# Four graph layers over an adjacency matrix, sparse path with dense fallback

A Trainium2 kernel in Tile, and a series of changes to it. Each change is traced through the code, then its result is given.

`sparse_path` runs four graph layers with `D` of 128 features and `NB` of 22 node blocks of 128 rows, and sets `flag` when its conditions fail, so that `general_path` runs after it. The first stage builds a nonzero pattern in `TOP`, multiplies it on TensorE with the three-part split `UW`, and loads the first 1536 columns of four `resident` row blocks. The next stage walks the column halves in `HALVES`: `half_of` takes each adjacency block from a `resident` tile or from a streamed `ah` tile, while `entries` gathers rows and finds each row's largest values on VectorE. The last two stages gather neighbour rows by index, and finish the attention layer and the message layer. Tile orders accesses by its own waits and slot releases, and `pinned` fixes the order, on each engine, of the instructions passed to it.

## The inputs

The reference program's inputs, by name, type and shape:

~~~text
x: float32 [2708, 128]
adj: float32 [2708, 2708]
L0_gnn_W: float32 [128, 128]
L0_gnn_a: float32 [256, 1]
L1_gnn_W: float32 [128, 128]
L1_gnn_b: float32 [128]
L2_gnn_W: float32 [128, 128]
L2_gnn_a: float32 [64]
L3_gnn_msg_w: float32 [128, 256]
L3_gnn_msg_b: float32 [128]
L3_gnn_upd_w: float32 [128, 256]
L3_gnn_upd_b: float32 [128]
L3_gnn_ln_w: float32 [128]
L3_gnn_ln_b: float32 [128]
~~~

## The kernel

This version passes the check below. Parts that the changes do not touch are left out, as marked.

~~~python
from contextlib import ExitStack
import concourse.bass as bass
import concourse.tile as tile
from concourse import mybir
from concourse._compat import with_exitstack
from concourse.masks import make_identity
F32 = mybir.dt.float32
BF16 = mybir.dt.bfloat16
U16 = mybir.dt.uint16
FP8 = mybir.dt.float8e5
I32 = mybir.dt.int32
U32 = mybir.dt.uint32
AF = mybir.ActivationFunctionType
ALU = mybir.AluOpType
AX = mybir.AxisListType
PSUM = bass.MemoryType.PSUM
DRAM = bass.MemoryType.DRAM
P = 128
BANK = 512
LN_EPS = 1e-5
ALPHA = 0.2
NEG_INF = -9000000000000000.0
MASK = 1e9
LOWEST = -3.4e38
HEADS = 4
SLOTS = 24
CAPS = (21, 13, 12, 11, 11, 10, 10, 9, 9, 9, 8, 8, 8, 7, 7, 6, 6, 6, 5, 5, 4, 2)
TABLE = (("kk", 32), ("lane", 128), ("part", 1), ("lt", 128), ("ident", 128))
def table():
    import numpy as np
    p = np.arange(P)[:, None]
    cols = {
        "kk": np.broadcast_to(np.arange(32), (P, 32)),
        "lane": np.broadcast_to(np.arange(P), (P, P)),
        "part": p,
        "lt": p < np.arange(P),
        "ident": p == np.arange(P),
    }
    return np.concatenate([cols[n].astype(np.float32) for n, _ in TABLE], axis=1)
# ... lines 40 to 64 left out
):
    nc = tc.nc
    N, D = x.shape
    NB = -(-N // P)
    NF = N // P
    NP = NB * P
    NC = -(-N // BANK)
    HD = D // HEADS
    HSCALE = float(HD) ** -0.5
    RESIDENT = 4
    HALVES = (range(0, 3), range(3, NC))
    FIRST = HALVES[0][-1] * BANK + BANK
    def rows(b):
        return min(P, N - b * P)
    def blk(b):
        return slice(b * P, (b + 1) * P)
    const = ctx.enter_context(tc.tile_pool(name="s_const", bufs=1))
    small = ctx.enter_context(tc.tile_pool(name="s_small", bufs=3))
    dram = ctx.enter_context(tc.tile_pool(name="s_dram", bufs=1, space=DRAM))
    W_ = 2 * D + 2 * HEADS + 2
    XD = const.tile([P, NB, W_], F32, name="XD")
    X = XD[:, :, :D]
    XP = XD[:, :, D : W_ - 2]
    H = XP[:, :, :D]
    DD = XD[:, :, W_ - 2 :]
# ... lines 90 to 95 left out
    TAB = const.tile([P, sum(w for _, w in TABLE)], F32, name="TAB")
# ... lines 97 to 102 left out
    def load_row(q, t, src):
        q.dma_start(t, src.partition_broadcast(P))
    W0 = const.tile([P, D], F32, name="W0")
    nc.scalar.dma_start(W0, w0)
    A1 = const.tile([P, D], F32, name="A1")
    load_row(nc.scalar, A1, a0[:D, :].rearrange("d o -> (d o)"))
    DG = const.tile([P, NB], F32, name="DG")
    nc.scalar.dma_start(DG, diag)
    W1 = const.tile([P, D], F32, name="W1")
    nc.gpsimd.dma_start(W1, w1T)
    B1 = const.tile([P, D], F32, name="B1")
    nc.gpsimd.memset(B1, 0.0)
    nc.gpsimd.dma_start(B1[:1, :], b1.partition_broadcast(1))
    W2 = const.tile([P, D + 2 * HEADS], F32, name="W2")
    nc.gpsimd.dma_start(W2[:, :D], w2)
    AJI = const.tile([P, 2 * HEADS], F32, name="AJI")
# ... lines 119 to 123 left out
    WD = const.tile([P, D], F32, name="WD")
    nc.gpsimd.dma_start(WD, msgT[D:, :])
    W3 = const.tile([P, 3 * D], F32, name="W3")
    nc.gpsimd.dma_start(W3[:, :D], msgT[:D, :])
    nc.gpsimd.dma_start(W3[:, 2 * D :], updT[:D, :])
    UB = const.tile([P, D], F32, name="UB")
    nc.gpsimd.dma_start(UB, updT[D:, :])
    BIAS = const.tile([P, 3 * D], F32, name="BIAS")
# ... lines 132 to 134 left out
    LN_W = const.tile([P, D], F32, name="LN_W")
    load_row(nc.gpsimd, LN_W, ln_w)
    LN_B = const.tile([P, D], F32, name="LN_B")
    load_row(nc.gpsimd, LN_B, ln_b)
    LT = const.tile([P, P], F32, name="LT")
    nc.gpsimd.tensor_copy(LT, part["lt"])
    ONES = const.tile([P, P], F32, name="ONES")
    nc.vector.memset(ONES, 1.0)
    LANE = const.tile([P, P], BF16, name="LANE")
    nc.gpsimd.tensor_copy(LANE, part["lane"])
    SUM = const.tile([P, NB], F32, name="SUM")
    HALF = const.tile([P, NB], F32, name="HALF")
    nc.gpsimd.memset(HALF, -0.5)
    FL = const.tile([P, 8], F32, name="FL")
    nc.gpsimd.memset(FL, 0.0)
    V = const.tile([P, NB, SLOTS], F32, name="V")
    nc.gpsimd.memset(V, 0.0)
    LIDX = const.tile([P, NB, SLOTS], U32, name="LIDX")
    PERM = const.tile([P, NB], U32, name="PERM")
    PERMF = const.tile([P, NB], F32, name="PERMF")
    RANK = const.tile([P, NB], U32, name="RANK")
    V_, S_, T_, G_ = nc.vector, nc.scalar, nc.tensor, nc.gpsimd
    newest = {}
    def pinned(i):
        e = i.ins.engine
        if e in newest:
            tc.add_manual_dep(
                i.ins, newest[e].name,
                mybir.DependencyInfo(mybir.DependencyClass.NoSync, mybir.DependencyReason.DATA),
                reason="order",
            )
        newest[e] = i.ins
        return i
    def rsqrt(dst, v, shape, tag, keep=lambda i: i):
        y = small.tile(shape, F32, name=f"rs_y{tag}")
        t = small.tile(shape, F32, name=f"rs_t{tag}")
# ... lines 171 to 178 left out
    def norm_sums(bs):
        n = len(bs)
        mean = small.tile([P, n], F32, name=f"ln_a{n}")
        low = small.tile([P, n], F32, name=f"ln_b{n}")
        var = small.tile([P, n], F32, name=f"ln_v{n}")
        rstd = small.tile([P, n], F32, name=f"ln_r{n}")
        away = small.tile([P, n], F32, name=f"ln_m{n}")
        pinned(G_.tensor_scalar(mean, SUM[:, bs[0] : bs[-1] + 1], -1.0 / D, None, ALU.mult))
        pinned(G_.tensor_scalar(low, mean, float(D) ** -0.5, None, ALU.mult))
        def squares():
            for i, b in enumerate(bs):
                junk = small.tile([P, D], F32, name="squares")
# ... lines 191 to 197 left out
        def norm():
            for i, b in enumerate(bs):
                pinned(S_.activation(
                    X[:, b, :], X[:, b, :], AF.Identity, bias=away[:, i : i + 1],
                    scale=rstd[:, i : i + 1],
                ))
        return squares, norm
    def groups(n):
        return [range(b, min(b + n, NB)) for b in range(0, NB, n)]
    def transposed(blocks, ps, name="tr_ps"):
        t = ps.tile([P, BANK], F32, name=name)
        for i, b in enumerate(blocks):
            nc.tensor.transpose(t[:, blk(i)], b, ident)
        xt = small.tile([P, BANK], F32, name="xt")
        nc.scalar.copy(xt[:, : len(blocks) * P], t[:, : len(blocks) * P])
        return xt
    HAVE = const.tile([P, NB], F32, name="HAVE")
    CNT = const.tile([P, NB], F32, name="CNT")
    stage = ExitStack()
    lists = stage.enter_context(tc.tile_pool(name="s_lists", bufs=1))
    held = stage.enter_context(tc.tile_pool(name="s_held", bufs=1))
    S = lists.tile([P, NP], F32, name="S")
    nc.gpsimd.memset(S[:, N:], 0.0)
    ACC = lists.tile([P, NB, 4], F32, name="ACC")
    UW = lists.tile([P, NB, 4], BF16, name="UW")
    nc.vector.memset(UW[:, :, 3:4], 1.0)
    F4 = lists.tile([P, NB, 4], BF16, name="F4")
    nc.vector.memset(F4[:, :, 3:4], 1.0)
    f = lists.tile([P, NB], F32, name="f")
    resident = {}
    def parts(dst, src, pool, n):
        rest = pool.tile([P, n], F32, name=f"rest{n}")
        nc.vector.tensor_copy(dst[:, :, 0], src)
        nc.vector.tensor_tensor(rest, src, dst[:, :, 0], ALU.subtract)
        nc.vector.tensor_copy(dst[:, :, 1], rest)
        nc.vector.tensor_tensor(rest, rest, dst[:, :, 1], ALU.subtract)
        nc.vector.tensor_copy(dst[:, :, 2], rest)
    incoming = stage.enter_context(tc.tile_pool(name="l_at", bufs=4))
    with (
        tc.tile_pool(name="s1", bufs=1) as one,
        tc.tile_pool(name="s1b", bufs=2) as sb,
        tc.tile_pool(name="s1_ps", bufs=2, space=PSUM) as ps,
        tc.tile_pool(name="s1_w", bufs=1, space=PSUM) as pw,
    ):
        TOP = one.tile([P, NB, NP], FP8, name="TOP")
        nc.vector.memset(TOP.bitcast(F32)[:, :, N // 4 :], 0.0)
        nc.vector.memset(TOP.bitcast(F32)[:, NF, : N // 4], 0.0)
        for bs in groups(4):
            for k in (bs[: NF - bs[0]], bs[NF - bs[0] :]):
                if len(k):
                    r = rows(k[0])
                    nc.sync.dma_start(
                        TOP[:r, k[0] : k[-1] + 1, :N],
                        high[k[0] * P : k[-1] * P + r, :].rearrange("(b p) n -> p b n", p=r),
                    )
        for jb in range(RESIDENT):
            a = resident[jb] = held.tile([P, N], F32, name=f"held{jb}")
            nc.sync.dma_start(a[:, :FIRST], adjT[jb * P : (jb + 1) * P, :FIRST])
        U = one.tile([P, NB], F32, name="U")
        ws = pw.tile([P, NB, 4], F32, name="w_ps")
        def features(bs):
            n = len(bs)
            g = slice(bs[0], bs[-1] + 1)
            xt = transposed([X[:, b, :] for b in bs], ps)
            t = ps.tile([P, 4, D], F32, name="hw_ps")
            for i, b in enumerate(bs):
                nc.tensor.matmul(t[:, i, :], xt[:, blk(i)], W0, start=True, stop=True)
            nc.scalar.copy(H[:, g, :], t[:, :n, :])
            for i, b in enumerate(bs):
                junk = sb.tile([P, D], F32, name="junk")
                nc.vector.scalar_tensor_tensor(
                    junk, t[:, i, :], 1.0, A1, ALU.mult, ALU.mult, accum_out=U[:, b : b + 1]
                )
            parts(UW[:, g, :], U[:, g], sb, n)
        def patterns(bs):
            for jb in bs:
                m = TOP[:, jb, :].bitcast(U16)[:, : N // 2]
                nc.vector.tensor_scalar(m, m, 0x2020, None, ALU.bitwise_and)
                for ib in range(NB):
                    nc.tensor.matmul(
                        ws[:, ib, :], TOP[:, jb, blk(ib)], UW[:, jb, :],
                        start=jb == 0 and ib == 0, stop=jb == NB - 1,
                        skip_group_check=True,
                    )
        todo = groups(4)
        features(todo[0])
        for i, bs in enumerate(todo):
            if i + 1 < len(todo):
                features(todo[i + 1])
            patterns(bs)
        t = ps.tile([P, BANK], F32, name="tr_ps")
        nc.tensor.transpose(t[:, :P], W2[:, :D], ident)
        w2t = sb.tile([P, D], F32, name="w2t")
        nc.scalar.copy(w2t, t[:, :P])
        t = ps.tile([P, 4, D], F32, name="hw_ps")
        nc.tensor.matmul(t[:, 0, : 2 * HEADS], w2t, AJI, start=True, stop=True)
        nc.scalar.copy(W2[:, D:], t[:, 0, : 2 * HEADS])
        e = one.tile([P, NB], F32, name="e")
        nc.vector.tensor_scalar(ACC, ws, 128.0, None, ALU.mult)
        nc.gpsimd.tensor_copy(HAVE, ACC[:, :, 3])
        nc.vector.tensor_reduce(e, ACC[:, :, 0:3], AX.X, ALU.add)
        nc.vector.scalar_tensor_tensor(e, e, ALPHA, e, ALU.mult, ALU.max)
        ends = one.tile([P, 2], F32, name="ends")
# ... lines 301 to 303 left out
        t = ps.tile([P, BANK], F32, name="tr_ps")
        nc.tensor.transpose(t[:2, :P], ends, ident)
        top = one.tile([2, 1], F32, name="top")
        nc.vector.tensor_reduce(top, t[:2, :P], AX.X, ALU.max)
        two = one.tile([2, 2], F32, name="two")
        nc.vector.tensor_scalar(two, ident[:2, :2], top, None, ALU.mult)
        t = ps.tile([P, 4, D], F32, name="hw_ps")[:, 0, :2]
        nc.tensor.matmul(t, ONES[:2, :], two, start=True, stop=True)
        neg = one.tile([P, 2], F32, name="neg")
# ... lines 313 to 315 left out
        span = one.tile([P, 2], F32, name="span")
# ... lines 317 to 320 left out
    def order(ps, nat):
        K = 32
        room = [nat.tile([P, N - 1], F32, name="nat") for _ in range(2)]
        at = [0, 0]
        def space(i, n, dtype):
            words = n if dtype != BF16 else -(-n // 2)
            t = room[i][:, at[i] : at[i] + words]
            at[i] += words
            return t if dtype == F32 else t.bitcast(dtype)[:, :n]
        def table_of(t, k):
            return t.rearrange("p (b k) -> p b k", k=k)
        def compare(t, shape, a, b):
            nc.vector.tensor_tensor(
                t, a.unsqueeze(2).to_broadcast(shape), b.unsqueeze(1).to_broadcast(shape),
                ALU.is_equal,
            )
# ... lines 337 to 354 left out
        t = ps.tile([P, BANK], F32, name="q_ps")[:, :K]
# ... lines 356 to 376 left out
        A = table_of(space(1, NB * P, BF16), P)
# ... lines 378 to 382 left out
        B = space(1, 2 * NB * NB, BF16).rearrange("p (b a k) -> p b a k", a=2, k=NB)
# ... lines 384 to 387 left out
        t = ps.tile([P, BANK], F32, name="q_ps")[:, : 2 * NB]
# ... lines 389 to 400 left out
    def degrees(ps, dinv, bs):
        n = len(bs)
        t = ps.tile([P, BANK], F32, name="q_ps")[:, : 2 * n].rearrange("p (b k) -> p b k", k=2)
        for i, b in enumerate(bs):
            pinned(T_.matmul(t[:, i, :], S[:, blk(b)], ONES[:, :2], start=True, stop=True))
        def rest():
            d1 = small.tile([P, n], F32, name=f"d1{n}")
            pinned(V_.tensor_scalar(d1, t[:, :, 0], 1.0, 1e-30, ALU.add, ALU.max))
            pinned(G_.tensor_tensor(dinv[:, bs[0] : bs[-1] + 1], d1, HALF[:, :n], ALU.pow))
        return rest
    IX = const.tile([P, NB, SLOTS], U32, name="IX")
    nc.gpsimd.memset(IX, 0)
    def entries(nat, junk):
        tiles = {}
        def load(b):
            if b < NB:
                t = tiles[b] = nat.tile([P, N - 1], F32, name="nat")
                pinned(nc.gpsimd.indirect_dma_start(
                    t, None, adjo, bass.IndirectOffsetOnAxis(ap=PERM[:, b : b + 1], axis=0)
                ))
        def firsts(bs):
            g = slice(bs[0], bs[-1] + 1)
            j = small.tile([P, NB], F32, name="jf")[:, g]
            up = small.tile([P, NB], F32, name="up")[:, g]
            pinned(V_.tensor_copy(j, IX[:, g, 0]))
            pinned(V_.tensor_tensor(up, j, PERMF[:, g], ALU.is_ge))
            pinned(V_.tensor_tensor(LIDX[:, g, 0], j, up, ALU.add))
        for b in range(3):
            load(b)
        yield 0.0
        for b in range(NB):
# ... lines 432 to 434 left out
            if pieces == 1:
                pinned(nc.vector.max(V[:, b, 0:8], t))
                yield 1.0
            else:
                c = junk.tile([P, 16 * 8], F32, name="cand")[:, : 8 * pieces]
# ... lines 440 to 448 left out
            for k in range(rounds):
                s = slice(8 * k, 8 * k + 8)
                pinned(nc.vector.max_index(IX[:, b, s], V[:, b, s], t))
                if k == rounds - 1:
                    load(b + 3)
                    if b == 15 or b == NB - 1:
                        firsts(range(0 if b == 15 else 16, b + 1))
                yield 1.0
    dinv = lists.tile([P, NB], F32, name="dinv")
    TA = dram.tile([NP, D + HEADS], F32, name="TA")
    TS = dram.tile([NP, W_], F32, name="TS")
    H2 = lists.tile([P, NB, D], F32, name="H2")
    with (
        tc.tile_pool(name="l_nat", bufs=3) as nat,
        tc.tile_pool(name="l_junk", bufs=1) as junk,
        tc.tile_pool(name="l_s", bufs=2) as sb,
        tc.tile_pool(name="l_acc", bufs=3, space=PSUM) as pa,
        tc.tile_pool(name="l_z", bufs=1, space=PSUM) as pz,
        tc.tile_pool(name="l_t", bufs=2, space=PSUM) as pt,
    ):
        short = junk.tile([P, BANK], F32, name="short")
        nc.gpsimd.memset(short, 0.0)
        signs = [junk.tile([P, 3 * BANK], BF16, name=f"sign{i}") for i in range(2)]
        passes = entries(nat, junk)
        due = [0.0]
        def search(n):
            due[0] += n
            while due[0] > 0.0:
                done = next(passes, None)
                if done is None:
                    break
                due[0] -= done
        def scaled(jb):
            pinned(S_.activation(H[:, jb, :], H[:, jb, :], AF.Copy, scale=f[:, jb : jb + 1]))
        def finish(layer, bs, sT):
            n = len(bs)
            g = slice(bs[0], bs[-1] + 1)
            o = pt.tile([P, BANK], F32, name="o_ps")
# ... lines 487 to 489 left out
            if layer:
                y = sb.tile([P, 4, D], F32, name="y1")
# ... lines 492 to 509 left out
            o = pt.tile([P, BANK], F32, name="o_ps")
# ... lines 511 to 513 left out
            xt = small.tile([P, BANK], F32, name="xt")
            pinned(S_.copy(xt[:, : n * P], o[:, : n * P]))
            yield
            if layer:
                K = D + 2 * HEADS
                ts = []
                for k in range(0, n, 2):
                    m = min(2, n - k)
                    t = pt.tile([P, BANK], F32, name="q_ps")[:, : 2 * K]
# ... lines 523 to 544 left out
            else:
                t = pt.tile([P, BANK], F32, name="q_ps").rearrange("p (b k) -> p b k", k=D)
# ... lines 547 to 555 left out
        def half_of(layer, h, weights, each, end, later):
            half = HALVES[h]
            lo, hi = half[0] * BANK, min(N, (half[-1] + 1) * BANK)
            acc = [pa.tile([P, BANK], F32, name="acc") for _ in half]
# ... lines 560 to 577 left out
            for n, jb in enumerate(turn):
                now = [s for k, s in steps if k <= n]
                for s in now:
                    next(s, None)
                r = rows(jb)
                if jb in resident:
                    a = resident[jb][:, lo:hi]
                else:
                    a = incoming.tile([P, 3 * BANK], F32, name="ah")[:, : hi - lo]
                    nc.sync.dma_start(a[:r], adjT[jb * P : jb * P + r, lo:hi])
                if n < NB - (RESIDENT if h else 1):
                    for i in range(len(half)):
                        product(n, jb, a, i)
                else:
                    last.append((n, jb, a))
                each(n, jb, a, lo, hi)
                for s in now:
                    next(s, None)
            ends, drain = [], []
            def step():
                for s in list(drain):
                    if next(s, 0) == 0 or next(s, 0) == 0:
                        drain.remove(s)
            for i, c in enumerate(half):
# ... lines 602 to 604 left out
                sT = short if w < BANK else sb.tile([P, BANK], F32, name="sT", bufs=3)
# ... lines 606 to 614 left out
        RZ = lists.tile([P, NB], F32, name="RZ")
# ... lines 616 to 618 left out
        for h, half in enumerate(HALVES):
            blocks = range(half[0] * 4, min(NB, half[-1] * 4 + 4))
            z = pz.tile([P, 12, 4], F32, name="z")
            behind, more = [], []
            def pattern(z=z, blocks=blocks, behind=behind):
                n, jb, m = behind.pop()
                r = rows(jb)
                for i in range(len(blocks)):
                    pinned(T_.matmul(
                        z[:, i, :], m[:r, blk(i)], F4[:r, jb, :],
                        start=n == 0 and i == 0, stop=n == NB - 1, skip_group_check=True,
                    ))
            def each0(n, jb, a, lo, hi, h=h, behind=behind, pattern=pattern, more=more):
# ... lines 632 to 634 left out
                m = signs[n % 2]
                if h and n < 2:
                    nc.gpsimd.memset(m[:, hi - lo :], 0.0)
                pinned(S_.activation(m[:r, : hi - lo], a[:r], AF.Sign))
                if behind:
                    pattern()
                behind.append((n, jb, m))
                if h == 0 and n == 0:
                    order(pt, nat)
                    next(passes)
                if jb not in resident:
                    first = jb == RESIDENT
                    s = resident[0][:r, lo:hi] if first else S[:r, lo:hi]
                    pinned(V_.tensor_tensor(S[:r, lo:hi], s, a[:r], ALU.add))
                if h == 0 and n in (9, 11, 13, 15):
                    b = (n - 9) // 2
                    nc.sync.dma_start(
                        resident[b][:, FIRST:], adjT[b * P : (b + 1) * P, FIRST:]
                    )
                b = {9: 1, 13: 2, 17: 3}.get(n, 0) if h == 0 else jb if jb in resident else 0
                if b:
                    pinned(V_.tensor_tensor(
                        S[:, lo:hi], S[:, lo:hi], resident[b][:, lo:hi], ALU.add
                    ))
                if h == 1 and n == 3:
                    more.append(degrees(pt, dinv, range(0, HALVES[1][0] * 4)))
                if h == 1 and n == 4:
                    more.pop()()
                if h or n >= 12:
                    search(0.62)
            def end0(z=z, blocks=blocks, pattern=pattern):
                pattern()
                g = slice(blocks[0], blocks[-1] + 1)
                sums = RZ[:, g]
                nb = len(blocks)
                pinned(V_.tensor_copy(CNT[:, g], z[:, :nb, 3]))
                pinned(V_.tensor_reduce(sums, z[:, :nb, 0:3], AX.X, ALU.add))
                pinned(V_.tensor_scalar(sums, sums, 1e-30, None, ALU.max))
                pinned(V_.reciprocal(sums, sums))
            later = half_of(0, h, H, each0, end0, later)
        for h, half in enumerate(HALVES):
            more = []
            def each1(n, jb, a, lo, hi, h=h, more=more):
                if h == 0 and n == 2:
                    more.append(degrees(pt, dinv, range(HALVES[1][0] * 4, NB)))
                if h == 0 and n == 3:
                    more.pop()()
                search(0.87)
            def end1():
                for _ in passes:
                    pass
            later = half_of(1, h, H2, each1, end1 if h else lambda: None, later)
    stage.close()
    TD = dram.tile([NP, D], F32, name="TD")
    late = ctx.enter_context(tc.tile_pool(name="late", bufs=1))
    OWN = late.tile([P, NB, W_], F32, name="OWN")
    X3 = late.tile([P, NB, D], F32, name="X3")
    with (
        tc.tile_pool(name="l2", bufs=1) as one,
        tc.tile_pool(name="l2b", bufs=2) as sb,
        tc.tile_pool(name="l2_ps", bufs=2, space=PSUM) as ps,
    ):
        sets = (range(0, 6), range(6, 12), range(12, 18), range(18, NB))
        gas = {}
        for k, bs in enumerate(sets):
            ga = gas[k] = one.tile([P, len(bs), D + HEADS], F32, name=f"ga{k}")
# ... lines 701 to 709 left out
        XO = OWN[:, :, :D]
        PO = OWN[:, :, D : 2 * D]
        SJ = OWN[:, :, 2 * D : 2 * D + HEADS]
        SI = OWN[:, :, 2 * D + HEADS : W_ - 2]
        j = one.tile([P, NB, SLOTS - 1], F32, name="jc")
        up = one.tile([P, NB, SLOTS - 1], F32, name="uc")
# ... lines 716 to 720 left out
        WC = one.tile([P, D], F32, name="WC")
        C = one.tile([P, D], F32, name="C")
        pinned(V_.tensor_scalar(C, ident, 1.0 / D, None, ALU.subtract))
        t = ps.tile([P, BANK], F32, name="tr_ps")
        pinned(T_.matmul(t[:, :D], C, WD, start=True, stop=True))
        pinned(S_.copy(WC, t[:, :D]))
        AM = one.tile([P, NB, 2], F32, name="AM")
        pinned(V_.tensor_scalar(AM[:, :, 1], V[:, :, 0], 1.0, MASK, ALU.subtract, ALU.mult))
        E = one.tile([P, NB, 2, HEADS], F32, name="E")
        mid = [None] * len(sets)
        def scaled_scores(k, i):
            g = slice(sets[k][0], sets[k][-1] + 1)
            e = E[:, g, i, :]
            pinned(V_.scalar_tensor_tensor(
                e, e, HSCALE, AM[:, g, i].unsqueeze(2).to_broadcast([P, len(sets[k]), HEADS]),
                ALU.mult, ALU.add,
            ))
        def own_scores(k):
            g = slice(sets[k][0], sets[k][-1] + 1)
            pinned(V_.tensor_scalar(
                AM[:, g, 0], OWN[:, g, W_ - 2], 1.0, MASK, ALU.subtract, ALU.mult
            ))
            pinned(V_.tensor_tensor(E[:, g, 0, :], SJ[:, g], SI[:, g], ALU.add))
            scaled_scores(k, 0)
            pinned(V_.tensor_tensor(XO[:, g], XO[:, g], PO[:, g], ALU.add))
        def shares(k):
# ... lines 747 to 751 left out
            top = sb.tile([P, 6, HEADS], F32, name="top", bufs=3)[:, :n]
# ... lines 753 to 756 left out
            p = sb.tile([P, 6, 2, HEADS], F32, name="p", bufs=3)[:, :n]
# ... lines 758 to 761 left out
        def rows2(k):
# ... lines 763 to 776 left out
            for lo in range(0, n, 4):
                some = bs[lo : lo + 4]
                t = ps.tile([P, BANK], F32, name="tr_ps")
                for i, b in enumerate(some):
                    pinned(T_.transpose(t[:, blk(i)], XO[:, b, :], ident))
                ts.append((lo, len(some), t))
            t = sb.tile([P, 4, 6], F32, name="sums", bufs=4)[:, :, :n]
            pinned(V_.tensor_reduce(t[:, 0], XO[:, g], AX.X, ALU.add))
# ... lines 785 to 787 left out
        def squares(k):
            bs = sets[k]
            ts, t = mid[k]
            for i, b in enumerate(bs):
                junk = small.tile([P, D], F32, name="squares")
                pinned(S_.activation(
                    junk, XO[:, b, :], AF.Square, bias=t[:, 1, i : i + 1], scale=float(D) ** -0.5,
                    accum_out=t[:, 2, i : i + 1],
                ))
            zs = []
            for lo, m, tr in ts:
                xt = small.tile([P, BANK], F32, name="xt")
                pinned(S_.copy(xt[:, : m * P], tr[:, : m * P]))
                z = ps.tile([P, 4, D], F32, name="d_ps", bufs=4)
                for i in range(m):
                    pinned(T_.matmul(z[:, i, :], xt[:, blk(i)], WC, start=True, stop=True))
                zs.append((lo, m, z))
            mid[k] = zs, t
        def roots(k):
            n = len(sets[k])
            zs, t = mid[k]
            pinned(V_.tensor_scalar(t[:, 2], t[:, 2], LN_EPS, None, ALU.add))
            rsqrt(t[:, 3], t[:, 2], [P, n], f"2_{n}", pinned)
            pinned(V_.tensor_tensor(t[:, 0], t[:, 0], t[:, 3], ALU.mult))
        def rows3(k):
            bs = sets[k]
            zs, t = mid[k]
            yd = sb.tile([P, 6, D], F32, name="yd")
# ... lines 816 to 826 left out
        def norm3(k):
            zs, t = mid[k]
            for i, b in enumerate(sets[k]):
                pinned(S_.activation(
                    X3[:, b, :], XO[:, b, :], AF.Identity, bias=t[:, 0, i : i + 1],
                    scale=t[:, 3, i : i + 1],
                ))
# ... lines 834 to 849 left out
    TURN = tuple(range(17)) + (19, 17, 20, 18, 21)
    SETS = ((0, 4), (4, 8), (8, 12), (12, 16), (16, 19), (19, 22))
    with (
        tc.tile_pool(name="l3", bufs=1) as one,
        tc.tile_pool(name="l3_g", bufs=4) as gp,
        tc.tile_pool(name="l3_w", bufs=2) as wp,
        tc.tile_pool(name="l3_o", bufs=3) as op,
        tc.tile_pool(name="l3_s", bufs=3) as sb,
        tc.tile_pool(name="l3_ps", bufs=2, space=PSUM) as ps,
    ):
        X3B = one.tile([P, NB, D], F32, name="X3B")
        pinned(V_.tensor_tensor(W3[:, D : 2 * D], W3[:, :D], WD, ALU.add))
        pinned(V_.tensor_tensor(X3B, X3, LN_B.unsqueeze(1).to_broadcast([P, NB, D]), ALU.add))
        def conditions():
            has = one.tile([P, NB, SLOTS], F32, name="has")
            pinned(V_.tensor_scalar(has, V, 0.0, None, ALU.is_gt))
            count = one.tile([P, NB], F32, name="count")
# ... lines 867 to 870 left out
            odd = one.tile([P, NB], F32, name="odd")
            pinned(V_.tensor_tensor(odd, CNT, HAVE, ALU.not_equal))
            pinned(V_.tensor_reduce(FL[:, 2:3], odd, AX.X, ALU.max))
            same = one.tile([P, NB, SLOTS - 1], F32, name="same")
# ... lines 875 to 877 left out
            gap = one.tile([P, NB], F32, name="gap")
# ... lines 879 to 883 left out
            lim = one.tile([P, 2], F32, name="lim")
# ... lines 885 to 889 left out
            worst = one.tile([P, 1], F32, name="worst")
            pinned(V_.tensor_reduce(worst, FL, AX.X, ALU.max))
            t = ps.tile([P, P], F32, name="xT_ps")
# ... lines 893 to 897 left out
        def product(t, parts):
            for n, (a, b) in enumerate(parts):
                pinned(T_.matmul(t, a, b, start=n == 0, stop=n == len(parts) - 1))
        def gathers(k):
            b = TURN[k]
            n = CAPS[b]
            G = Gs[k] = gp.tile([P, CAPS[0], D], F32, name="G")
            for s in range(n):
                pinned(G_.indirect_dma_start(
                    G[:, s, :], None, TD,
                    bass.IndirectOffsetOnAxis(ap=LIDX[:, b, s : s + 1], axis=0),
                ))
        def terms(k):
            t = ps.tile([P, P], F32, name="xT_ps")
            pinned(T_.transpose(t, X3[:, TURN[k], :], ident))
            xT = sb.tile([P, P], F32, name="xT")
            pinned(S_.copy(xT, t))
            m = ps.tile([P, 2 * D], F32, name="sd_ps")
            product(m, ((ONES, BIAS[:, : 2 * D]), (xT, W3[:, : 2 * D])))
            mids[k] = m, xT
        def diagonals(k):
            b = TURN[k]
            n = CAPS[b]
            W = Ws[k] = wp.tile([P, CAPS[0] + 1, P], F32, name="W")
            for s in range(n):
                pinned(S_.activation(W[:, s, :], ident, AF.Copy, scale=V[:, b, s : s + 1]))
            pinned(S_.activation(W[:, n, :], ident, AF.Copy, scale=OWN[:, b, W_ - 2 : W_ - 1]))
        def messages(k):
            n = CAPS[TURN[k]]
            G, m = Gs.pop(k), mids[k][0]
            M = Ms[k] = wp.tile([P, CAPS[0] + 1, D], F32, name="M")
            s_ = m[:, :D].unsqueeze(1).to_broadcast([P, n, D])
            pinned(V_.tensor_tensor(M[:, :n, :], G[:, :n, :], s_, ALU.add))
            pinned(S_.activation(M[:, n, :], m[:, D : 2 * D], AF.Gelu))
            pinned(S_.activation(M[:, :n, :], M[:, :n, :], AF.Gelu))
        def update(k):
# ... lines 934 to 936 left out
            t = ps.tile([P, P], F32, name="aT_ps")
            product(t, [(M[:, s, :], W[:, s, :]) for s in (n, *range(n))])
            aT = sb.tile([P, P], F32, name="aT")
            pinned(S_.copy(aT, t))
            t = ps.tile([P, D], F32, name="f_ps")
            product(t, ((ONES, BIAS[:, 2 * D :]), (xT, W3[:, 2 * D :]), (aT, UB)))
            if not j:
                ys[i] = op.tile([P, 4, D], F32, name="yo")
                sums[i] = op.tile([P, 4, 2], F32, name="mv")
            pinned(S_.activation(ys[i][:, j, :], t, AF.Gelu))
        def stats(dst, src):
            st = small.tile([P, 6], F32, name="bn_s3")
            pinned(V_.bn_stats(st, src))
            pinned(V_.bn_aggr(dst, st))
        def added(k):
            i, j = place[k]
            h = ys[i][:, j, :]
            pinned(V_.tensor_tensor(h, h, X3[:, TURN[k], :], ALU.add))
            stats(sums[i][:, j, :], h)
        def norms(i):
# ... lines 957 to 959 left out
            def inverse():
                v = small.tile([P, n], F32, name=f"l3_v{n}")
                pinned(V_.tensor_scalar(v, mv[:, :n, 1], LN_EPS, None, ALU.add))
                r = small.tile([P, n], F32, name=f"l3_r{n}")
                rsqrt(r, v, [P, n], f"3_{n}", pinned)
                return r
            r = inverse()
            for j in range(n):
# ... lines 968 to 971 left out
                pinned(V_.scalar_tensor_tensor(
                    h, h, r[:, j : j + 1], X3B[:, TURN[lo + j], :], ALU.mult, ALU.add
                ))
            for j in range(n):
# ... lines 976 to 1033 left out
):
    nc = tc.nc
    N, D = x.shape
    NB = -(-N // P)
    NF = N // P
    NC = -(-N // BANK)
    HD = D // HEADS
    HSCALE = float(HD) ** -0.5
    def rows(b):
        return min(P, N - b * P)
    def cols(c):
        return slice(c * BANK, min(N, (c + 1) * BANK))
    const = ctx.enter_context(tc.tile_pool(name="const", bufs=1))
    small = ctx.enter_context(tc.tile_pool(name="small", bufs=4))
    dram = ctx.enter_context(tc.tile_pool(name="scratch", bufs=1, space=DRAM))
    ident = const.tile([P, P], F32, name="ident")
    make_identity(nc, ident)
    X = const.tile([P, NB, D], F32, name="X")
    XT = const.tile([P, N], F32, name="XT")
    H = const.tile([P, NB, D], F32, name="H")
    def load_weight(src, name):
        t = const.tile(list(src.shape), F32, name=name)
        nc.sync.dma_start(t, src)
        return t
    def load_row(src, name):
        t = const.tile([P, D], F32, name=name)
        nc.sync.dma_start(t, src.partition_broadcast(P))
        return t
# ... lines 1062 to 1065 left out
    A0 = const.tile([D, 2], F32, name="A0")
# ... lines 1067 to 1070 left out
    MA = load_weight(msgT[:D, :], "MA")
    MB = load_weight(msgT[D:, :], "MB")
    UA = load_weight(updT[:D, :], "UA")
    UB = load_weight(updT[D:, :], "UB")
    B1 = load_row(b1, "B1")
    MSG_B = load_row(msg_b, "MSG_B")
    UPD_B = load_row(upd_b, "UPD_B")
    LN_W = load_row(ln_w, "LN_W")
    LN_B = load_row(ln_b, "LN_B")
    MV = const.tile([P, NB, 2], F32, name="MV")
    nc.gpsimd.memset(MV, 1.0)
    deg = const.tile([P, NB], F32, name="deg")
    nc.gpsimd.memset(deg, 1.0)
    def inverse_sqrt(dst, v, shape):
        s = small.tile(shape, F32, name="isq_s")
        nc.scalar.activation(s, v, AF.Sqrt)
        q = small.tile(shape, F32, name="isq_q")
        nc.vector.reciprocal(q, s)
        nc.vector.tensor_tensor(q, q, v, ALU.mult)
        nc.vector.tensor_tensor(q, q, s, ALU.add)
        nc.vector.tensor_scalar(q, q, 0.5, None, ALU.mult)
        nc.vector.reciprocal(dst, q)
    def row_stats(Y, b):
        r = rows(b)
        st = small.tile([P, 6], F32, name="bn_st")
        nc.vector.bn_stats(st[:r], Y[:r, b, :])
        nc.vector.bn_aggr(MV[:r, b, :], st[:r])
    def normalise(Y):
        v = small.tile([P, NB], F32, name="ln_v")
        nc.vector.tensor_scalar(v, MV[:, :, 1], LN_EPS, None, ALU.add)
        rstd = small.tile([P, NB], F32, name="ln_r")
        inverse_sqrt(rstd, v, [P, NB])
        for b in range(NB):
            r = rows(b)
            nc.vector.tensor_scalar(
                Y[:r, b, :], Y[:r, b, :], MV[:r, b, 0:1], rstd[:r, b : b + 1],
                ALU.subtract, ALU.mult,
            )
    def transpose_blocks(dst, src, ps):
        for b0 in range(0, NB, 4):
            n = min(N, (b0 + 4) * P) - b0 * P
            t = ps.tile([P, BANK], F32, name="tr_ps")
            for b in range(b0, min(b0 + 4, NB)):
                r = rows(b)
                o = (b - b0) * P
                nc.tensor.transpose(t[:, o : o + r], src[:r, b, :], ident[:r, :r])
            nc.scalar.copy(dst[:, b0 * P : b0 * P + n], t[:, :n])
    def project(b, w, ps, name="pj_ps"):
        r = rows(b)
        t = ps.tile([P, w.shape[1]], F32, name=name)
        nc.tensor.matmul(t[:r], XT[:, b * P : b * P + r], w, start=True, stop=True)
        return t
    def project_T(dst, w, ps):
        m = w.shape[1]
        for c in range(NC):
            k = cols(c)
            t = ps.tile([P, BANK], F32, name="pt_ps")
            nc.tensor.matmul(t[:m, : k.stop - k.start], w, XT[:, k], start=True, stop=True)
            nc.scalar.copy(dst[:, k], t[:m, : k.stop - k.start])
    def transpose_weights(dst, src, r, ps):
        for g, b0 in enumerate(range(0, NB, 4)):
            bs = range(b0, min(b0 + 4, NB))
            t = ps.tile([P, 4, P], F32, name="tw_ps")
# ... lines 1134 to 1145 left out
    e_rows = dram.tile([2, N], F32, name="e_rows")
    U = const.tile([P, NB, 3], F32, name="U")
    with (
        tc.tile_pool(name="l0a", bufs=1) as sb,
        tc.tile_pool(name="l0a_ps", bufs=2, space=PSUM) as ps,
    ):
        transpose_blocks(XT, X, ps)
        hwT = sb.tile([P, N], F32, name="hwT")
        project_T(hwT, W0, ps)
        for b in range(NB):
# ... lines 1156 to 1158 left out
            u = ps.tile([P, 2], F32, name="u_ps")
# ... lines 1160 to 1162 left out
    with (
        tc.tile_pool(name="l0b", bufs=3) as sb,
        tc.tile_pool(name="l0b_ps", bufs=1, space=PSUM) as ps,
    ):
        acc = ps.tile([2, NC * BANK], F32, name="e_ps")
        for b in range(NB):
            r = rows(b)
            at = sb.tile([P, N], F32, name="at")
            nc.sync.dma_start(at[:r], adjT[b * P : b * P + r, :])
            pos = sb.tile([P, N], F32, name="pos")
            nc.vector.tensor_scalar(pos[:r], at[:r], 0.0, None, ALU.is_gt)
            neg = sb.tile([P, N], F32, name="neg")
# ... lines 1175 to 1182 left out
        e = sb.tile([2, N], F32, name="e")
        nc.vector.tensor_copy(e, acc[:, :N])
        lr = sb.tile([2, N], F32, name="lr")
        nc.vector.scalar_tensor_tensor(lr, e, ALPHA, e, ALU.mult, ALU.max)
        nc.sync.dma_start(e_rows, lr)
    with (
        tc.tile_pool(name="l0c_e", bufs=1) as eb,
        tc.tile_pool(name="l0c", bufs=2) as sb,
        tc.tile_pool(name="l0c_t", bufs=3, space=PSUM) as ps,
        tc.tile_pool(name="l0c_o", bufs=2, space=PSUM) as pso,
    ):
        ep = eb.tile([P, N], F32, name="ep")
        nc.sync.dma_start(ep, e_rows[0, :].partition_broadcast(P))
        em = eb.tile([P, N], F32, name="em")
        nc.sync.dma_start(em, e_rows[1, :].partition_broadcast(P))
        for b in range(NB):
            r = rows(b)
            a = sb.tile([P, N], F32, name="a")
            nc.sync.dma_start(a[:r], adj[b * P : b * P + r, :])
            sc = sb.tile([P, N], F32, name="sc")
            nc.vector.scalar_tensor_tensor(sc[:r], a[:r], 0.0, ep[:r], ALU.is_gt, ALU.mult)
            t = sb.tile([P, N], F32, name="t")
            nc.vector.scalar_tensor_tensor(t[:r], a[:r], 0.0, em[:r], ALU.is_lt, ALU.mult)
            nc.gpsimd.tensor_tensor(sc[:r], sc[:r], t[:r], ALU.add)
            none = sb.tile([P, N], F32, name="none")
            nc.vector.tensor_scalar(none[:r], a[:r], 0.0, NEG_INF, ALU.is_equal, ALU.mult)
            top = small.tile([P, 1], F32, name="top")
# ... lines 1210 to 1213 left out
            total = small.tile([P, 1], F32, name="total")
# ... lines 1215 to 1217 left out
            pt = sb.tile([P, NB, P], F32, name="pt")
            transpose_weights(pt, a, r, ps)
            o = pso.tile([P, D], F32, name="o")
# ... lines 1221 to 1231 left out
    dinv = const.tile([P, NB], F32, name="dinv")
    with (
        tc.tile_pool(name="l1", bufs=3) as sb,
        tc.tile_pool(name="l1s", bufs=1) as one,
    ):
        d1 = one.tile([P, NB], F32, name="d1")
# ... lines 1238 to 1242 left out
        with tc.tile_pool(name="l1a_ps", bufs=2, space=PSUM) as ps:
# ... lines 1244 to 1251 left out
        sumT = one.tile([P, N], F32, name="sumT")
        with tc.tile_pool(name="l1b_ps", bufs=1, space=PSUM) as ps:
            acc = ps.tile([P, NC * BANK], F32, name="c_ps")
            for b in range(NB):
                r = rows(b)
                at = sb.tile([P, N], F32, name="at")
# ... lines 1258 to 1265 left out
        with tc.tile_pool(name="l1c_ps", bufs=4, space=PSUM) as ps:
            for b in range(NB):
                r = rows(b)
                t = ps.tile([P, D], F32, name="s_ps")
                nc.tensor.transpose(t[:r], sumT[:, b * P : b * P + r], ident)
                y = sb.tile([P, D], F32, name="y")
# ... lines 1272 to 1278 left out
    with (
        tc.tile_pool(name="l2_one", bufs=1) as one,
        tc.tile_pool(name="l2", bufs=2) as sb,
    ):
        sj = one.tile([P, HEADS, N], F32, name="sj")
        si = one.tile([P, NB, HEADS], F32, name="si")
        with (
            tc.tile_pool(name="l2a", bufs=1) as pre,
            tc.tile_pool(name="l2a_ps", bufs=2, space=PSUM) as ps,
        ):
            aj = pre.tile([P, 1], F32, name="aj")
            AI = pre.tile([P, HEADS], F32, name="AI")
# ... lines 1291 to 1295 left out
            AJ = pre.tile([P, P], F32, name="AJ")
            nc.vector.tensor_copy(AJ, aj.to_broadcast([P, P]))
            transpose_blocks(XT, X, ps)
            xpT = pre.tile([P, N], F32, name="xpT")
            project_T(xpT, W2, ps)
            for h in range(HEADS):
                k = slice(h * HD, (h + 1) * HD)
                for c in range(NC):
                    w = cols(c).stop - cols(c).start
                    t = ps.tile([P, BANK], F32, name="pt_ps")
                    nc.tensor.matmul(t[:, :w], AJ[k, :], xpT[k, cols(c)], start=True, stop=True)
                    nc.scalar.copy(sj[:, h, cols(c)], t[:, :w])
            for b in range(NB):
# ... lines 1309 to 1311 left out
                u = ps.tile([P, HEADS], F32, name="u_ps")
                nc.tensor.matmul(u[:r], xpT[:, b * P : b * P + r], AI, start=True, stop=True)
                nc.vector.tensor_copy(si[:r, b, :], u[:r])
        with (
            tc.tile_pool(name="l2_t", bufs=3, space=PSUM) as ps,
            tc.tile_pool(name="l2_o", bufs=2, space=PSUM) as pso,
        ):
            for b in range(NB):
                r = rows(b)
                a = sb.tile([P, N], F32, name="a")
                nc.sync.dma_start(a[:r], adj[b * P : b * P + r, :])
                nc.vector.tensor_scalar(a[:r], a[:r], 1.0, MASK, ALU.subtract, ALU.mult)
                for h in range(HEADS):
                    e = sb.tile([P, N], F32, name="e")
# ... lines 1326 to 1328 left out
                    top = small.tile([P, 1], F32, name="top")
# ... lines 1330 to 1333 left out
                    p = sb.tile([P, N], F32, name="p")
                    total = small.tile([P, 1], F32, name="total")
# ... lines 1336 to 1338 left out
                    pt = sb.tile([P, NB, P], F32, name="pt")
                    transpose_weights(pt, p, r, ps)
                    k2 = slice(h * HD, (h + 1) * HD)
                    o = pso.tile([P, HD], F32, name="o")
# ... lines 1343 to 1353 left out
    d_rows = dram.tile([D, N], F32, name="d_rows")
    with (
        tc.tile_pool(name="l3_one", bufs=1) as one,
    ):
        S = H
        agg = one.tile([P, NB, D], F32, name="agg")
        with (
            tc.tile_pool(name="l3a", bufs=1) as pre,
            tc.tile_pool(name="l3a_ps", bufs=2, space=PSUM) as ps,
        ):
            transpose_blocks(XT, X, ps)
            dT = pre.tile([P, N], F32, name="dT")
# ... lines 1366 to 1372 left out
        with (
            tc.tile_pool(name="l3_adj", bufs=1) as ab,
            tc.tile_pool(name="l3_d", bufs=2) as db,
            tc.tile_pool(name="l3_m", bufs=3) as mb,
        ):
            for b0 in range(0, NB, per):
                bs = range(b0, min(b0 + per, NB))
                res = {}
                for b in bs:
                    res[b] = ab.tile([P, N], F32, name=f"adj{b}", tag=f"adj{b - b0}")
                    nc.sync.dma_start(res[b][: rows(b)], adj[b * P : b * P + rows(b), :])
                for d in range(D):
                    row = db.tile([P, N], F32, name="row")
                    nc.sync.dma_start(row, d_rows[d, :].partition_broadcast(P))
                    for b in bs:
                        r = rows(b)
                        m = mb.tile([P, N], F32, name="m")
# ... lines 1390 to 1394 left out
        with (
            tc.tile_pool(name="l3b", bufs=1) as sb,
            tc.tile_pool(name="l3b_ps", bufs=2, space=PSUM) as ps,
        ):
            aggT = sb.tile([P, N], F32, name="aggT")
            transpose_blocks(aggT, agg, ps)
            for b in range(NB):
                r = rows(b)
                t = ps.tile([P, D], F32, name="f_ps")
                nc.tensor.matmul(t[:r], XT[:, b * P : b * P + r], UA, start=True, stop=False)
                nc.tensor.matmul(t[:r], aggT[:, b * P : b * P + r], UB, start=False, stop=True)
                y = small.tile([P, D], F32, name="y")
# ... lines 1407 to 1411 left out
            for b in range(NB):
                r = rows(b)
                y = small.tile([P, D], F32, name="y")
# ... lines 1415 to 1418 left out
            normalise(X)
    nc.sync.dma_start(out[: NF * P, :].rearrange("(b p) d -> p b d", p=P), X[:, :NF, :])
    if NF < NB:
        nc.sync.dma_start(out[NF * P :, :], X[: rows(NF), NF, :])
def off_diagonal(a):
    n = len(a)
    return a.reshape(-1)[1:].reshape(n - 1, n + 1)[:, :-1].reshape(n, n - 1)
def kernel(**inputs):
    import numpy as np
    import concourse.bacc as bacc
    from concourse.bass_utils import run_bass_kernel_spmd
    g = {k: np.asarray(v) for k, v in inputs.items()}
    laid = {
        "x": g["x"],
        "adj": g["adj"],
        "adjT": g["adj"].T,
        "w0": g["L0_gnn_W"],
        "a0": g["L0_gnn_a"],
        "w1T": g["L1_gnn_W"].T,
        "b1": g["L1_gnn_b"],
        "w2": g["L2_gnn_W"],
        "a2": g["L2_gnn_a"].reshape(-1, 1),
        "msgT": g["L3_gnn_msg_w"].T,
        "msg_b": g["L3_gnn_msg_b"],
        "updT": g["L3_gnn_upd_w"].T,
        "upd_b": g["L3_gnn_upd_b"],
        "ln_w": g["L3_gnn_ln_w"],
        "ln_b": g["L3_gnn_ln_b"],
        "adjo": np.pad(off_diagonal(g["adj"]), ((0, -len(g["adj"]) % P), (0, 0))),
        "diag": np.pad(g["adj"].diagonal(), (0, -len(g["adj"]) % P)).reshape(-1, P).T,
        "high": g["adj"].T.astype(mybir.dt.np(FP8)),
        "table": table(),
    }
    nc = bacc.Bacc("TRN2", target_bir_lowering=False, num_devices=1)
    arrays, args = {}, []
    for name, a in laid.items():
        a = np.ascontiguousarray(a)
        arrays[f"in_{name}"] = a
        args.append(
            nc.dram_tensor(f"in_{name}", a.shape, mybir.dt.from_np(a.dtype), kind="ExternalInput").ap()
        )
    out = nc.dram_tensor("out_x", g["x"].shape, F32, kind="ExternalOutput").ap()
    with tile.TileContext(nc) as tc:
        with tc.tile_pool(name="keep", bufs=1) as keep:
            flag = keep.tile([1, 1], I32, name="flag")
            sparse_path(tc, *args, out, flag)
            dense = nc.values_load(flag, min_val=0, max_val=1)
            with tc.If(dense > 0):
                general_path(tc, *args[:-4], out)
    r = run_bass_kernel_spmd(nc, [arrays], core_ids=[0])
    return r.results[0]["out_x"]
~~~

## The check

Each version is built for the chip and then run in the instruction-level simulator with its race detector on. The run must end, and the outputs must be finite and agree with the reference within bounds. A version can fail by a data race (a PSUM bank conflict among them), a semaphore race, a deadlock, NaN or inf, wrong values, a read of memory that it has not written, or a refusal by the build. The simulator fills memory that was never written with NaN and refuses most reads of bytes that still belong to an earlier tile. Tile gives a tile its slot at its first write; tiles of one tag take their slots in the order in which the code first writes them, while other ready work may be reordered; a deadlock over slots is found when the kernel is built.

## Change 1, to the kernel above

~~~diff
--- before.py
+++ after.py
@@ -459,6 +459,7 @@
     TS = dram.tile([NP, W_], F32, name="TS")
     H2 = lists.tile([P, NB, D], F32, name="H2")
     with (
+        tc.tile_pool(name="l_at", bufs=4) as stream,
         tc.tile_pool(name="l_nat", bufs=3) as nat,
         tc.tile_pool(name="l_junk", bufs=1) as junk,
         tc.tile_pool(name="l_s", bufs=2) as sb,
@@ -583,7 +584,7 @@
                 if jb in resident:
                     a = resident[jb][:, lo:hi]
                 else:
-                    a = incoming.tile([P, 3 * BANK], F32, name="ah")[:, : hi - lo]
+                    a = stream.tile([P, 3 * BANK], F32, name="ah")[:, : hi - lo]
                     nc.sync.dma_start(a[:r], adjT[jb * P : jb * P + r, lo:hi])
                 if n < NB - (RESIDENT if h else 1):
                     for i in range(len(half)):
~~~

The change takes the `ah` tiles from a new four-slot pool `stream`, opened with the `l_` pools after the first stage, and leaves `incoming` open without tiles. Two things are to be checked: whether loads into `ah` wait for the last accesses to first-stage tiles whose bytes they take, and whether the two pools named `l_at` can coexist and fit in SBUF.

`TOP` takes 22 × 2816 = 61,952 bytes a partition, and its last readers are the matmuls in `patterns`. All first-stage instructions are written before `half_of` is called, and none of them reads an `ah` tile. Tile gives each tile a release that depends on all its accessors, and an `ah` load into released bytes waits for it. The Trainium skill's DMA page puts such a wait on the issuing sequencer, before dispatch. So no load overwrites bytes in use, and the wait cannot close a circle.

An `ah` tile is 3 × 512 × 4 = 6,144 bytes, so four slots need 24,576. `incoming` was open beside the `l_` pools, so those bytes were already counted there; with no tag it now has no slot, and `stream` holds the same amount. The first stage holds 24,576 fewer. The `ah` tiles are asked of the pool object `stream`, and `incoming` has no tile left that could share a tag with them; one `TileContext` already opens a pool named `l2` in each path, though not both at once. `last` defers at most four blocks, at most one of them in an `ah` tile, which four slots can hold. Both pools fit, and every load is ordered.

Verdict: it passes the check.

Result: the version passed the check.

## Change 2, to the kernel above

~~~diff
--- before.py
+++ after.py
@@ -646,11 +646,6 @@
                     first = jb == RESIDENT
                     s = resident[0][:r, lo:hi] if first else S[:r, lo:hi]
                     pinned(V_.tensor_tensor(S[:r, lo:hi], s, a[:r], ALU.add))
-                if h == 0 and n in (9, 11, 13, 15):
-                    b = (n - 9) // 2
-                    nc.sync.dma_start(
-                        resident[b][:, FIRST:], adjT[b * P : (b + 1) * P, FIRST:]
-                    )
                 b = {9: 1, 13: 2, 17: 3}.get(n, 0) if h == 0 else jb if jb in resident else 0
                 if b:
                     pinned(V_.tensor_tensor(
~~~

The change deletes the four loads in `each0` that fill columns `FIRST:` of the `resident` tiles during the first half. Two things are to be checked: whether columns `FIRST:` of every `resident` tile are written before the second half reads them, and whether the additions into `S` at `n` of 9, 13 and 17 read only columns that the earlier loads wrote.

`FIRST` is 2 × 512 + 512 = 1536. The first stage fills each `held` tile with `nc.sync.dma_start(a[:, :FIRST], adjT[jb * P : (jb + 1) * P, :FIRST])`, which is columns 0 to 1535. The deleted loads wrote columns 1536 to `N` − 1 for `b` of 0 to 3. In the second half `lo` is 3 × 512 = 1536 and `hi` is `N`, above 2688 with 22 blocks. For `jb` 0, `a = resident[jb][:, lo:hi]` is over 1,100 columns of `held0` without a writer, and `pinned(S_.activation(m[:r, : hi - lo], a[:r], AF.Sign))` reads them. At `jb == RESIDENT` the operand `s = resident[0][:r, lo:hi]` reads them as well. Tile has no earlier write to wait for, so nothing holds these reads back.

At `n` of 9, 13 and 17 in the first half, `lo:hi` is 0 to 1536, so `resident[1]`, `resident[2]` and `resident[3]` are read only where the first loads wrote. Those additions are fine. The second half reads unwritten bytes of `held0`, and whatever they hold would enter the sums.

Verdict: it reads memory that it has not written, or goes out of bounds.

Result: the version read memory that it had not written, or went out of bounds.

~~~text
RuntimeError: Attempt to read data for sbuf tensor held0_171 (id: 41) accessed memory that's uninitialized
~~~

## Change 3, on top of change 1

~~~diff
--- before.py
+++ after.py
@@ -6,8 +6,6 @@
 from concourse.masks import make_identity
 F32 = mybir.dt.float32
 BF16 = mybir.dt.bfloat16
-U16 = mybir.dt.uint16
-FP8 = mybir.dt.float8e5
 I32 = mybir.dt.int32
 U32 = mybir.dt.uint32
 AF = mybir.ActivationFunctionType
@@ -73,7 +71,6 @@
     HSCALE = float(HD) ** -0.5
     RESIDENT = 4
     HALVES = (range(0, 3), range(3, NC))
-    FIRST = HALVES[0][-1] * BANK + BANK
     def rows(b):
         return min(P, N - b * P)
     def blk(b):
@@ -232,30 +229,19 @@
         nc.vector.tensor_copy(dst[:, :, 1], rest)
         nc.vector.tensor_tensor(rest, rest, dst[:, :, 1], ALU.subtract)
         nc.vector.tensor_copy(dst[:, :, 2], rest)
-    incoming = stage.enter_context(tc.tile_pool(name="l_at", bufs=4))
     with (
         tc.tile_pool(name="s1", bufs=1) as one,
+        tc.tile_pool(name="s1h", bufs=4) as stream,
         tc.tile_pool(name="s1b", bufs=2) as sb,
         tc.tile_pool(name="s1_ps", bufs=2, space=PSUM) as ps,
         tc.tile_pool(name="s1_w", bufs=1, space=PSUM) as pw,
     ):
-        TOP = one.tile([P, NB, NP], FP8, name="TOP")
-        nc.vector.memset(TOP.bitcast(F32)[:, :, N // 4 :], 0.0)
-        nc.vector.memset(TOP.bitcast(F32)[:, NF, : N // 4], 0.0)
+        U = one.tile([P, NB], F32, name="U")
+        masks = [one.tile([P, NP], BF16, name=f"mask{i}") for i in range(2)]
+        for m in masks:
+            nc.gpsimd.memset(m[:, N:], 0.0)
+        ws = pw.tile([P, NB, 4], F32, name="w_ps")
         for bs in groups(4):
-            for k in (bs[: NF - bs[0]], bs[NF - bs[0] :]):
-                if len(k):
-                    r = rows(k[0])
-                    nc.sync.dma_start(
-                        TOP[:r, k[0] : k[-1] + 1, :N],
-                        high[k[0] * P : k[-1] * P + r, :].rearrange("(b p) n -> p b n", p=r),
-                    )
-        for jb in range(RESIDENT):
-            a = resident[jb] = held.tile([P, N], F32, name=f"held{jb}")
-            nc.sync.dma_start(a[:, :FIRST], adjT[jb * P : (jb + 1) * P, :FIRST])
-        U = one.tile([P, NB], F32, name="U")
-        ws = pw.tile([P, NB, 4], F32, name="w_ps")
-        def features(bs):
             n = len(bs)
             g = slice(bs[0], bs[-1] + 1)
             xt = transposed([X[:, b, :] for b in bs], ps)
@@ -269,22 +255,26 @@
                     junk, t[:, i, :], 1.0, A1, ALU.mult, ALU.mult, accum_out=U[:, b : b + 1]
                 )
             parts(UW[:, g, :], U[:, g], sb, n)
-        def patterns(bs):
             for jb in bs:
-                m = TOP[:, jb, :].bitcast(U16)[:, : N // 2]
-                nc.vector.tensor_scalar(m, m, 0x2020, None, ALU.bitwise_and)
+                r = rows(jb)
+                if jb < RESIDENT:
+                    a = resident[jb] = held.tile([P, N], F32, name=f"held{jb}")
+                    nc.sync.dma_start(a, adjT[jb * P : (jb + 1) * P, :])
+                    m = masks[jb % 2]
+                    sign = stream.tile([P, N], BF16, name="hi")
+                    nc.scalar.activation(sign, a, AF.Sign)
+                    nc.scalar.activation(m[:, :N], sign, AF.Square)
+                else:
+                    a = stream.tile([P, N], BF16, name="hi")
+                    nc.sync.dma_start(a[:r], high[jb * P : jb * P + r, :])
+                    m = masks[jb % 2]
+                    nc.vector.tensor_scalar(m[:r, :N], a[:r], 0.0, None, ALU.not_equal)
                 for ib in range(NB):
                     nc.tensor.matmul(
-                        ws[:, ib, :], TOP[:, jb, blk(ib)], UW[:, jb, :],
+                        ws[:, ib, :], m[:r, blk(ib)], UW[:r, jb, :],
                         start=jb == 0 and ib == 0, stop=jb == NB - 1,
                         skip_group_check=True,
                     )
-        todo = groups(4)
-        features(todo[0])
-        for i, bs in enumerate(todo):
-            if i + 1 < len(todo):
-                features(todo[i + 1])
-            patterns(bs)
         t = ps.tile([P, BANK], F32, name="tr_ps")
         nc.tensor.transpose(t[:, :P], W2[:, :D], ident)
         w2t = sb.tile([P, D], F32, name="w2t")
@@ -293,7 +283,7 @@
         nc.tensor.matmul(t[:, 0, : 2 * HEADS], w2t, AJI, start=True, stop=True)
         nc.scalar.copy(W2[:, D:], t[:, 0, : 2 * HEADS])
         e = one.tile([P, NB], F32, name="e")
-        nc.vector.tensor_scalar(ACC, ws, 128.0, None, ALU.mult)
+        nc.vector.tensor_copy(ACC, ws)
         nc.gpsimd.tensor_copy(HAVE, ACC[:, :, 3])
         nc.vector.tensor_reduce(e, ACC[:, :, 0:3], AX.X, ALU.add)
         nc.vector.scalar_tensor_tensor(e, e, ALPHA, e, ALU.mult, ALU.max)
@@ -647,11 +637,6 @@
                     first = jb == RESIDENT
                     s = resident[0][:r, lo:hi] if first else S[:r, lo:hi]
                     pinned(V_.tensor_tensor(S[:r, lo:hi], s, a[:r], ALU.add))
-                if h == 0 and n in (9, 11, 13, 15):
-                    b = (n - 9) // 2
-                    nc.sync.dma_start(
-                        resident[b][:, FIRST:], adjT[b * P : (b + 1) * P, FIRST:]
-                    )
                 b = {9: 1, 13: 2, 17: 3}.get(n, 0) if h == 0 else jb if jb in resident else 0
                 if b:
                     pinned(V_.tensor_tensor(
@@ -1424,6 +1409,10 @@
 def off_diagonal(a):
     n = len(a)
     return a.reshape(-1)[1:].reshape(n - 1, n + 1)[:, :-1].reshape(n, n - 1)
+def high_halves(a):
+    import numpy as np
+    a = np.ascontiguousarray(a)
+    return a.view(mybir.dt.np(BF16))[:, 1::2]
 def kernel(**inputs):
     import numpy as np
     import concourse.bacc as bacc
@@ -1447,7 +1436,7 @@
         "ln_b": g["L3_gnn_ln_b"],
         "adjo": np.pad(off_diagonal(g["adj"]), ((0, -len(g["adj"]) % P), (0, 0))),
         "diag": np.pad(g["adj"].diagonal(), (0, -len(g["adj"]) % P)).reshape(-1, P).T,
-        "high": g["adj"].T.astype(mybir.dt.np(FP8)),
+        "high": high_halves(g["adj"].T),
         "table": table(),
     }
     nc = bacc.Bacc("TRN2", target_bir_lowering=False, num_devices=1)
~~~

The change replaces the FP8 `TOP` with streamed BF16 halves and two alternating `masks`, and loads each `resident` tile whole in the first stage. Two things are to be checked: whether `masks` hold one exactly at nonzero entries so that `ACC` is right without the factor 128, and whether `half_of` takes `ah` from the open `l_at` pool although `stream` is bound twice.

For `jb` of 4 and above, `hi` holds the upper 16 bits of each float32, which are zero, sign aside, only below 2^-133 in magnitude; `ALU.not_equal` writes 1 or 0. For `jb` 0 to 3, `AF.Sign` then `AF.Square` gives 1 or 0, exact in BF16. Columns `N` to 2815 of both `masks` are zeroed, and the last block uses only `N` − 2688 rows of both operands, so every byte read is written. A mask's next write waits for the 22 matmuls that read it. The version it starts from kept bit 0x20 of an E5M2 byte, which is 2^-7, hence its factor 128. With ones, `nc.vector.tensor_copy(ACC, ws)` holds the sums, and column 3 the counts.

`stream` is first `s1h` with four `hi` slots, then rebound to `l_at` when the `l_` block opens. `half_of` looks the name up when called, and its calls stand inside that block, so `ah` comes from the open pool. Whole `resident` loads also cover columns 1536 to `N` − 1. Masks and `hi` need at most 6 × 5,632 = 33,792 bytes, against 61,952 for `TOP`.

Verdict: it passes the check.

Result: the version passed the check.
